# A change to a kernel

A Trainium2 kernel in Tile for eight cores. Each change is traced through the code before it is run; then its result is given, and at the end why.

## The inputs

From the reference program:

~~~python
kernel_name = 'mk_sandwich_d1_jaxref_r8_e53ea6'
~~~

The reference program's inputs, by name, type and shape, before any split over the cores:

~~~text
L0_attn_x: bfloat16 [8, 1024, 128]
L0_attn_Wq: bfloat16 [1024, 128]
L0_attn_Wk: bfloat16 [1024, 128]
L0_attn_Wv: bfloat16 [2048, 128]
L0_attn_Wb: bfloat16 [16, 128]
L0_attn_Wa: bfloat16 [16, 128]
L0_attn_A_log: bfloat16 [16]
L0_attn_dt_bias: bfloat16 [16]
L0_attn_Wo: bfloat16 [128, 2048]
L0_attn_conv_q: bfloat16 [1024, 4]
L0_attn_conv_k: bfloat16 [1024, 4]
L0_attn_conv_v: bfloat16 [2048, 4]
L0_ffn_W_r: bfloat16 [128, 128]
L0_ffn_W_k: bfloat16 [128, 128]
L0_ffn_W_v: bfloat16 [128, 128]
L0_ffn_mu_r: bfloat16 [128]
L0_ffn_mu_k: bfloat16 [128]
~~~

## The kernel

This version passes the check below. Lines that stand in the diff are not repeated here, as marked.

~~~python
import concourse.bass as bass
import concourse.tile as tile
from concourse import mybir
from concourse.masks import make_identity
F32 = mybir.dt.float32
BF = mybir.dt.bfloat16
I32 = mybir.dt.int32
ALU = mybir.AluOpType
ACTF = mybir.ActivationFunctionType
AX = mybir.AxisListType
T = 1024
NCH = 16
# ... lines 13 to 24 stand in the diff
        tc.sbuf_pool(name="work", bufs=2) as wp,
        tc.psum_pool(name="ps", bufs=1) as pp,
    ):
        BUFS = {"f": 2, "s": 2, "o": 2, "p": 2}
# ... lines 29 to 35 stand in the diff
            y = wp.tile(shape, F32, name="rs_y", tag="rs_y%d" % shape[1])
            t = wp.tile(shape, F32, name="rs_t", tag="rs_t%d" % shape[1])
            V.tensor_scalar(y[:].bitcast(I32), x.bitcast(I32), 1, -1, ALU.logical_shift_right, ALU.bitwise_xor)
            V.tensor_scalar_add_int(y[:].bitcast(I32), y[:].bitcast(I32), 0x5F3759DF + 1)
            for it in range(iters):
                V.scalar_tensor_tensor(t[:], x, -0.5, y[:], ALU.mult, ALU.mult)
                V.tensor_tensor(t[:], t[:], y[:], ALU.mult)
                o = out if it == iters - 1 else y[:]
                V.scalar_tensor_tensor(o, t[:], 1.5, y[:], ALU.add, ALU.mult)
        ident = cp.tile([128, 128], BF, name="ident")
        make_identity(nc, ident[:])
        xs = cp.tile([128, NT, 128], BF, name="xs")
        SP.dma_start(out=xs[:], in_=ins["L0_attn_x"][0].rearrange("(n p) d -> p n d", p=128))
        cv = cp.tile([128, 32, 4], BF, name="cv")
        for nm, o, n in (("k", 0, 8), ("q", 8, 8), ("v", 16, 16)):
            SP.dma_start(out=cv[:, o:o + n, :], in_=ins["L0_attn_conv_" + nm][:, :].rearrange("(n p) j -> p n j", p=128))
        wab = cp.tile([48, 128], BF, name="wab")
        V.memset(wab[:], 0.0)
        SP.dma_start(out=wab[0:16, :], in_=ins["L0_attn_Wa"][:, :])
        SP.dma_start(out=wab[32:48, :], in_=ins["L0_attn_Wb"][:, :])
        alog = cp.tile([16, 2], BF, name="alog")
        SP.dma_start(out=alog[:, 0:1], in_=ins["L0_attn_A_log"][:].unsqueeze(1))
        SP.dma_start(out=alog[:, 1:2], in_=ins["L0_attn_dt_bias"][:].unsqueeze(1))
        fraw = cp.tile([128, 3, 128], BF, name="fraw")
        mu = cp.tile([128, 2], BF, name="mu")
        for j, nm in enumerate(("r", "k", "v")):
            SP.dma_start(out=fraw[:, j, :], in_=ins["L0_ffn_W_" + nm][:, :])
        for j, nm in enumerate(("r", "k")):
            SP.dma_start(out=mu[:, j:j + 1], in_=ins["L0_ffn_mu_" + nm][:].unsqueeze(1))
        xT = cp.tile([128, 3 + T], BF, name="xT")
        G.memset(xT[:, 0:3], 0.0)
        st = wp.tile([128, NT, 6], F32, name="st", bufs=1)
        mv = wp.tile([128, NT, 2], F32, name="mv", bufs=1)
        for n in range(NT):
            V.bn_stats(st[:, n, :], xs[:, n, :])
            V.bn_aggr(mv[:, n, :], st[:, n, :])
        ve = wp.tile([128, NT], F32, name="ve", bufs=1)
        rstd = wp.tile([128, NT], F32, name="rstd", bufs=1)
        V.tensor_scalar(ve[:], mv[:, :, 1], 1e-5, None, ALU.add)
        rsqrt(rstd[:], ve[:], [128, NT])
        xn = wp.tile([128, NT, 128], BF, name="xn", tag="t2", bufs=2)
        for n in range(NT):
            V.tensor_scalar(xn[:, n, :], xs[:, n, :], mv[:, n, 0:1], rstd[:, n:n + 1], ALU.subtract, ALU.mult)
        pt = ps1(BF)
# ... lines 80 to 86 stand in the diff
            ident[:, 0:64].unsqueeze(1).to_broadcast([128, 8, 64]),
            ident[:, 64:128].unsqueeze(1).to_broadcast([128, 8, 64]),
            ALU.add,
        )
        neg64 = cp.tile([128, 64], BF, name="neg64")
        V.tensor_scalar(neg64[:], identT[:, 0, :], -1.0, None, ALU.mult)
        two64 = cp.tile([128, 64], BF, name="two64")
        V.tensor_scalar(two64[:], identT[:, 0, :], 2.0, None, ALU.mult)
        ones1 = cp.tile([128, 1], BF, name="ones1")
        V.memset(ones1[:], 1.0)
        bones = cp.tile([128, 2], BF, name="bones")
        V.memset(bones[:], 0.0)
        V.memset(bones[0:64, 0:1], 1.0)
        V.memset(bones[64:128, 1:2], 1.0)
        selA = cp.tile([128, 8, 128], BF, name="selA")
        selG = cp.tile([128, 8, 128], BF, name="selG")
        idA = wp.tile([128, 16], BF, name="idA", bufs=1)
        V.tensor_tensor(idA[:], ident[:, 0:16], ident[:, 32:48], ALU.add)
        for hh in range(2):
            V.tensor_copy(selA[:, :, hh * 64:(hh + 1) * 64],
                          idA[:, hh * 8:hh * 8 + 8].unsqueeze(2).to_broadcast([128, 8, 64]))
            V.tensor_copy(selG[:, :, hh * 64:(hh + 1) * 64],
                          ident[:, 64 + hh * 8:64 + hh * 8 + 8].unsqueeze(2).to_broadcast([128, 8, 64]))
        wT = [None] * 4
        def prep(g):
            nm, base, runs = (("k", 0, ((0, 8),)), ("q", 8, ((0, 8),)), ("v", 16, ((0, 4), (8, 4))), ("v", 16, ((4, 4), (12, 4))))[g]
            wraw = bp.tile([128, 8, 128], BF, name="wraw", tag="wraw", bufs=1)
            src = ins["L0_attn_W" + nm][:, :].rearrange("(n p) d -> p n d", p=128)
            q = 0
# ... lines 116 to 128 stand in the diff
                p = ps1(BF, tag="p" if g else None)
                for t in range(8):
                    PE.transpose(p[:, t * 128:(t + 1) * 128], ws[:, t, :], ident[:])
                if g == 1:
# ... lines 133 to 139 stand in the diff
        V.tensor_copy(wabT[:], pw[:, 0:48])
        cs = cp.tile([48, 4], F32, name="cs")
        V.memset(cs[:, 0:1], -1.0)
        V.memset(cs[:, 1:2], 0.0)
        V.memset(cs[:, 2:3], -0.5)
        V.memset(cs[:, 3:4], 0.34657359)
        V.memset(cs[0:16, 0:1], 1.0)
        V.memset(cs[0:16, 3:4], 0.0)
        V.tensor_copy(cs[0:16, 1:2], alog[:, 1:2])
        gbuf = bp.tile([48, 2, T], F32, name="gbuf", tag="F")
        gbuf2 = bp.tile([48, 2, T], F32, name="gbuf2", tag="D")
        sp = gbuf[:, 0, :]
        for s in range(2):
            pab = ps1()
            PE.matmul(pab[0:48, :], wabT[:], xT[:, 3 + s * 512:3 + (s + 1) * 512], start=True, stop=True)
            A.activation(sp[:, s * 512:(s + 1) * 512], pab[0:48, :], ACTF.Softplus, bias=cs[:, 1:2], scale=cs[:, 0:1])
        ea = cp.tile([16, 1], F32, name="ea")
        A.activation(ea[:], alog[:, 0:1], ACTF.Exp)
        V.tensor_scalar(cs[0:16, 2:3], ea[:], -1.0, None, ALU.mult)
        ex = gbuf[:, 1, :]
        A.activation(ex, sp, ACTF.Exp, bias=cs[:, 3:4], scale=cs[:, 2:3])
        rows = cp.tile([128, T], BF, name="rows")
        G.memset(rows[:], 0.0)
        V.tensor_scalar(rows[96:112, :], ex[32:48, :], 1e-18, None, ALU.max)
        ares = gbuf[0:16, 0, :]
        V.tensor_copy(rows[0:16, :], ex[0:16, :])
        V.tensor_tensor(ares, ex[0:16, :], rows[0:16, :], ALU.subtract)
        V.tensor_copy(rows[32:48, :], ares)
        c0 = lambda ap: ap.rearrange("p (c s) -> p c s", s=64)[:, :, 0:1]
        b0 = gbuf2[0:16, 0, :]
        V.memset(b0, 0.0)
        V.tensor_copy(c0(b0), c0(ex[0:16, :]))
        V.memset(c0(rows[0:16, :]), 0.0)
        V.memset(c0(rows[32:48, :]), 0.0)
        V.memset(c0(ex[0:16, :]), 0.0)
# ... lines 175 to 181 stand in the diff
                for q, base in ((0, 64), (1, 96)):
                    PE.matmul(ptk[hh * 64:(hh + 1) * 64, c * 16 + q * 8:c * 16 + q * 8 + 8],
                              rows[:, c * 64:(c + 1) * 64], ident[:, base + hh * 8:base + hh * 8 + 8], start=True, stop=True)
        tok = cp.tile([128, NCH, 2, 8], F32, name="tok")
        V.tensor_copy(tok[:], ptk[:, 0:256].rearrange("p (c q i) -> p c q i", q=2, i=8))
        sbG = cp.tile([128, NCH, 8], F32, name="sbG")
# ... lines 188 to 198 stand in the diff
                PE.matmul(p[:], selA[:, i, :], rows[:, s * 512:(s + 1) * 512], start=True, stop=True)
                V.tensor_tensor_scan(f512(DM[:, i, c8, :]), p[:], identT[:].rearrange("p c t -> p (c t)"), 0.0, ALU.mult, ALU.add)
        kt = bp.tile([128, NCH, 8, 64], BF, name="kt", tag="A")
        KT = bp.tile([128, 8, NCH, 64], BF, name="KT", tag="B")
        NTt = bp.tile([128, 8, NCH, 64], BF, name="NTt", tag="D")
        nk2 = cp.tile([128, NCH, 8], F32, name="nk2")
        sig = cp.tile([128, NCH, 8], F32, name="sig")
# ... lines 206 to 226 stand in the diff
            for c2 in range(s * 4, s * 4 + 4):
                p = ps1(BF)
                for cc in range(2):
                    c = c2 * 2 + cc
                    (V if cc else G).tensor_tensor(kt[:, c], kt[:, c], sig[:, c, :].unsqueeze(2).to_broadcast([128, 8, 64]), ALU.mult)
                    for i in range(8):
                        for hh in range(2):
                            h = slice(hh * 64, hh * 64 + 64)
                            PE.transpose(p[h, cc * 512 + i * 64:cc * 512 + (i + 1) * 64], kt[h, c, i, :], ident[h, hh * 64:hh * 64 + 64])
# ... lines 236 to 244 stand in the diff
                    for hh in range(2):
                        h = slice(hh * 64, hh * 64 + 64)
                        PE.matmul(pk[h, c * 64:(c + 1) * 64], KT[h, i, s * 8 + c, :], KT[h, i, s * 8 + c, :], start=True, stop=True)
                V.tensor_tensor(f512(NTt[:, i, c8, :]), pk[:], dneg[:], ALU.mult)
                if i % 2:
                    A.copy(ntm[:, :, i * 8:(i + 1) * 8], NTt[:, i, c8].rearrange("p c t -> p t c"))
                else:
                    G.tensor_copy(ntm[:, :, i * 8:(i + 1) * 8], NTt[:, i, c8].rearrange("p c t -> p t c"))
            Tu = cp.tile([128, 32 * 66], BF, name="Tu%d" % s)
            Tu4 = Tu[:, 0:2048].rearrange("p (t s b) -> p t s b", t=32, b=2)
            Tus[s] = Tu4
            for sb in range(2):
                for tg in range(2):
                    p = ps1()
                    for t in range(16):
                        for hh in range(2):
                            h = slice(hh * 64, hh * 64 + 64)
# ... lines 262 to 283 stand in the diff
        GQ = QT
        nq = cp.tile([128, NT, 16], F32, name="nq")
        VV = bp.tile([128, NCH, 8, 128], BF, name="VV", tag="VV")
        def qproj(s):
            for i in range(8):
                p = ps1(tag="p")
                for j in range(4):
                    PE.matmul(p[:], wT[1][:, j, i * 128:(i + 1) * 128],
                              xT[:, s * 512 + j:s * 512 + j + 512], start=(j == 0), stop=(j == 3))
                A.activation(f512(QT[:, i, s * 8:(s + 1) * 8, :]), p[:], ACTF.Silu)
        def vproj(b, s):
            for c in range(s * 8, s * 8 + 8):
                p = ps1(tag="p")
                for j in range(4):
                    for hh in range(2):
                        PE.matmul(p[hh * 64:(hh + 1) * 64, :], xT[:, c * 64 + j:c * 64 + j + 64],
                                  wT[2 + b][:, j, hh * 512:(hh + 1) * 512], start=(j == 0), stop=(j == 3))
                A.activation(VV[:, c, b * 4:(b + 1) * 4, :].rearrange("p i d -> p (i d)"), p[:], ACTF.Silu)
# ... lines 302 to 328 stand in the diff
            PE.matmul(pg[:, i * 16:(i + 1) * 16], selG[:, i, :],
                      rows[:].rearrange("k (c s) -> k c s", s=64)[:, :, 63], start=True, stop=True)
# ... lines 331 to 364 stand in the diff
                                PE.matmul(p[h, t * 64:(t + 1) * 64], P[h, tg * 8 + t, :, :].rearrange("p a b -> p (a b)"), identT[h, 0, :], start=True, stop=True)
                        o = dst[:, :, sb * 32 + tg * 8:sb * 32 + tg * 8 + 8].rearrange("p u t -> p t u")
                        iv = p[:].rearrange("p (t u) -> p t u", t=8)
                        if tg % 2 == 0:
# ... lines 369 to 378 stand in the diff
                for c in range(8):
# ... lines 380 to 388 stand in the diff
                for c in range(8):
                    for hh in range(2):
                        h = slice(hh * 64, hh * 64 + 64)
# ... lines 392 to 451 stand in the diff
                for i in ir:
                    for hh in range(2):
                        h = slice(hh * 64, hh * 64 + 64)
                        PE.matmul(pu[h, (i % 4) * 128:(i % 4 + 1) * 128], TT[h, i, c, :], VV[h, c, i, :], start=(i % 4 == 0), stop=(c == 0), skip_group_check=True)
                if c > 0:
                    for i in ir:
# ... lines 458 to 523 stand in the diff
            PE.matmul(pr[:, 0:128], cur, fT[:, 0, :], start=True, stop=False)
# ... lines 525 to 562 stand in the diff
~~~

## The check

Each version is built for the chip and then run in the instruction-level simulator with its race detector on. The run must end, and the outputs must be finite and agree with the reference within bounds. A version can fail by a data race, a semaphore race, a deadlock, NaN or inf, wrong values, a read of memory that it has not written, or a refusal by the build. The simulator fills memory that was never written with NaN and refuses most reads of bytes that still belong to an earlier tile. Tile gives a tile its slot at its first write; tiles of one tag take their slots in the order in which the code first writes them, while other ready work may be reordered; a deadlock over slots is found when the kernel is built.

## Change 1, to the kernel above

~~~diff
--- before.py
+++ after.py
@@ -13,12 +13,9 @@
 NT = 8
 def input_shard_spec():
     return {"L0_attn_x": (("core_a", "core_b", "hbm"), None, None)}
-def kernel(tc, ins, outs, dbg=None, gather=True):
+def kernel(tc, ins, outs):
     nc = tc.nc
     V, A, G, PE, SP = nc.vector, nc.scalar, nc.gpsimd, nc.tensor, nc.sync
-    def D(name, ap):
-        if dbg is not None:
-            dbg(name, ap)
     with (
         tc.sbuf_pool(name="const", bufs=1) as cp,
         tc.sbuf_pool(name="big", bufs=1) as bp,
@@ -29,7 +26,7 @@
         rot = [0]
         def ps1(dt=F32, tag=None, name="b1"):
             if tag is None:
-                tag = "fso"[rot[0] % 3]
+                tag = "fo"[rot[0] % 2]
                 rot[0] += 1
             return pp.tile([128, 512 if dt == F32 else 1024], dt, tag=tag, bufs=BUFS[tag], name=name)
         def rsqrt(out, x, shape, iters=2):
@@ -80,7 +77,6 @@
         for n in range(NT):
             PE.transpose(pt[:, n * 128:(n + 1) * 128], xn[:, n, :], ident[:])
         A.copy(xT[:, 3:3 + T], pt[:])
-        D("xT", xT[:])
         identT = cp.tile([128, 8, 64], BF, name="identT")
         V.tensor_tensor(
             identT[:],
@@ -116,13 +112,13 @@
             for (o, n) in runs:
                 A.dma_start(out=wraw[:, q:q + n, :], in_=src[:, o:o + n, :])
                 q += n
-            w = bp.tile([128, 4, 1024], BF, name="wT%d" % g, tag="w", bufs=2)
+            w = bp.tile([128, 4, 1024], BF, name="wT%d" % g, tag=("P" if g == 2 else "w"), bufs=(1 if g == 2 else 2))
             wT[g] = w
             for j in range(4):
                 ws = wp.tile([128, 8, 128], BF, name="ws", tag="t2", bufs=2)
                 q = 0
                 for (o, n) in runs:
-                    V.tensor_tensor(
+                    (G if g else V).tensor_tensor(
                         ws[:, q:q + n, :], wraw[:, q:q + n, :],
                         cv[:, base + o:base + o + n, j:j + 1].to_broadcast([128, n, 128]), ALU.mult)
                     q += n
@@ -133,7 +129,6 @@
                     A.copy(w[:, j, :].rearrange("d (i h x) -> d h i x", h=2, x=64), p[:].rearrange("d (h i x) -> d h i x", h=2, i=8))
                 else:
                     A.copy(w[:, j, :], p[:])
-        prep(0)
         pw = ps1(BF)
         PE.transpose(pw[:, 0:48], wab[:], ident[0:48, 0:48])
         wabT = cp.tile([128, 48], BF, name="wabT")
@@ -175,7 +170,6 @@
         gr = gbuf2[0:16, 1, :]
         V.tensor_tensor_scan(gr, ex[0:16, :], b0, 0.0, ALU.mult, ALU.add)
         V.tensor_copy(rows[64:80, :], gr)
-        D("rows", rows[:])
         ptk = ps1()
         for c in range(NCH):
             for hh in range(2):
@@ -188,11 +182,11 @@
         V.tensor_tensor(sbG[:], tok[:, :, 0, :], tok[:, :, 1, :], ALU.mult)
         rb = cp.tile([128, 8, NCH], F32, name="rb")
         V.reciprocal(rb[:], tok[:, :, 1, :].rearrange("p c i -> p i c"))
-        D("tok", tok[:])
+        prep(0)
         DM = bp.tile([128, 8, NCH, 64], BF, name="DM", tag="C")
         d63 = cp.tile([128, 8, NCH], BF, name="d63")
         f512 = lambda ap: ap.rearrange("p c t -> p (c t)")
-        for s in range(2):
+        def dmat(s):
             for i in range(8):
                 c8 = slice(s * 8, s * 8 + 8)
                 p = ps1()
@@ -206,21 +200,22 @@
         Tus = [None, None]
         def kproj(s):
             for c in range(s * 8, s * 8 + 8):
-                p = ps1()
+                p = ps1(tag="s")
                 for j in range(4):
                     for hh in range(2):
                         PE.matmul(p[hh * 64:(hh + 1) * 64, :], xT[:, c * 64 + j:c * 64 + j + 64],
                                   wT[0][:, j, hh * 512:(hh + 1) * 512], start=(j == 0), stop=(j == 3))
                 A.activation(kt[:, c].rearrange("p i d -> p (i d)"), p[:], ACTF.Silu)
-                sq = wp.tile([128, 8, 64], BF, name="sq", tag="kn", bufs=3)
+                sq = wp.tile([128, 8, 64], BF, name="sq", tag="kn", bufs=4)
                 if c % 2:
                     A.activation(sq[:], kt[:, c], ACTF.Square)
                 else:
                     G.tensor_tensor(sq[:], kt[:, c], kt[:, c], ALU.mult)
                 V.tensor_reduce(nk2[:, c, :], sq[:], AX.X, ALU.add)
+        def knorm(s):
             c8 = slice(s * 8, s * 8 + 8)
-            nkc = wp.tile([128, 64], F32, name="nkc")
-            rk = wp.tile([128, 64], F32, name="rk")
+            nkc = wp.tile([128, 64], F32, name="nkc", bufs=1)
+            rk = wp.tile([128, 64], F32, name="rk", bufs=1)
             V.tensor_scalar(nkc[:], nk2[:, c8, :].rearrange("p c i -> p (c i)"), 1e-12, None, ALU.max)
             rsqrt(rk[:], nkc[:], [128, 64])
             V.tensor_tensor(sig[:, c8, :], rk[:].rearrange("p (c i) -> p c i", i=8), tok[:, c8, 1, :], ALU.mult)
@@ -236,9 +231,9 @@
                 A.copy(KT[:, :, c2 * 2:c2 * 2 + 2, :], p[:].rearrange("p (c i s) -> p i c s", c=2, i=8))
         def nmat(s):
             c8 = slice(s * 8, s * 8 + 8)
-            ntm = bp.tile([128, 64, 64], BF, name="ntm", tag=("E0", "P")[s])
+            ntm = bp.tile([128, 64, 64], BF, name="ntm", tag="E0")
             for i in range(8):
-                dneg = wp.tile([128, 512], BF, name="dneg", tag="kn", bufs=3)
+                dneg = wp.tile([128, 512], BF, name="dneg", tag="kn", bufs=4)
                 V.tensor_tensor(dneg[:], identT[:].rearrange("p c t -> p (c t)"), f512(DM[:, i, c8, :]), ALU.subtract)
                 pk = ps1()
                 for c in range(8):
@@ -262,22 +257,49 @@
                             PE.matmul(p[h, t * 32:(t + 1) * 32], ntm[h, sb * 32 + tg * 16 + t, :], identT[h, 0, sb * 32:sb * 32 + 32], start=True, stop=True)
                     A.copy(Tu4[:, tg * 16:(tg + 1) * 16, :, sb], p[:].rearrange("p (t s) -> p t s", t=16))
             V.memset(Tu[:].rearrange("p (k r) -> p k r", r=66)[:, :, 0:2], 1.0)
-        def subst(s):
-            Tu4 = Tus[s]
+        def subst():
             for j in range(1, 31):
                 n = 31 - j
-                tmp = wp.tile([128, 240 * 2], BF, name="tmp", bufs=1)
-                tv = tmp[:, 0:n * j * 2].rearrange("p (t s b) -> p t s b", t=n, b=2)
-                V.tensor_tensor(
-                    tv, Tu4[:, j + 1:32, j:j + 1, :].to_broadcast([128, n, j, 2]),
-                    Tu4[:, j:j + 1, 0:j, :].to_broadcast([128, n, j, 2]), ALU.mult)
-                V.tensor_tensor(Tu4[:, j + 1:32, 0:j, :], Tu4[:, j + 1:32, 0:j, :], tv, ALU.add)
+                tvs = []
+                for s in range(2):
+                    tmp = wp.tile([128, 512], BF, name="tmp%d" % s, tag="kn", bufs=4)
+                    tv = tmp[:, 0:n * j * 2].rearrange("p (t s b) -> p t s b", t=n, b=2)
+                    tvs.append(tv)
+                    V.tensor_tensor(
+                        tv, Tus[s][:, j + 1:32, j:j + 1, :].to_broadcast([128, n, j, 2]),
+                        Tus[s][:, j:j + 1, 0:j, :].to_broadcast([128, n, j, 2]), ALU.mult)
+                for s in range(2):
+                    V.tensor_tensor(Tus[s][:, j + 1:32, 0:j, :], Tus[s][:, j + 1:32, 0:j, :], tvs[s], ALU.add)
+        woT = cp.tile([128, 16, 128], BF, name="woT")
+        woraw = bp.tile([128, 16, 128], BF, name="woraw", tag="P")
+        SP.dma_start(out=woraw[:], in_=ins["L0_attn_Wo"][:, :].rearrange("m (h v) -> m h v", h=16))
+        for g in range(2):
+            p = ps1(BF, tag="p")
+            for h in range(8):
+                PE.transpose(p[:, h * 128:(h + 1) * 128], woraw[:, g * 8 + h, :], ident[:])
+            A.copy(woT[:, g * 8:(g + 1) * 8, :].rearrange("p h m -> p (h m)"), p[:])
+        pf = ps1(BF, tag="p")
+        for j in range(3):
+            PE.transpose(pf[:, j * 128:(j + 1) * 128], fraw[:, j, :], ident[:])
+        fT = cp.tile([128, 5, 128], BF, name="fT")
+        V.tensor_scalar(fT[:, 4, :], pf[:, 256:384], 0.5, None, ALU.mult)
+        muf = cp.tile([128, 2, 2], F32, name="muf")
+        V.tensor_copy(muf[:, :, 0], mu[:])
+        V.tensor_scalar(muf[:, :, 1], mu[:], -1.0, 1.0, ALU.mult, ALU.add)
+        for j in range(2):
+            for q in range(2):
+                V.tensor_scalar(fT[:, j * 2 + q, :], pf[:, j * 128:(j + 1) * 128], muf[:, j, q:q + 1], None, ALU.mult)
+        dmat(0)
         kproj(0)
+        knorm(0)
+        kproj(1)
         nmat(0)
-        kproj(1)
+        knorm(1)
+        dmat(1)
         V.tensor_copy(d63[:], DM[:, :, :, 63])
         nmat(1)
-        subst(0)
+        with tc.high_priority(offset=3000):
+            subst()
         prep(1)
         QT = bp.tile([128, 8, NCH, 64], BF, name="QT", tag="F")
         MT = DM
@@ -302,27 +324,30 @@
         def mmat(s):
             c8 = slice(s * 8, s * 8 + 8)
             n4 = slice(s * 4, s * 4 + 4)
-            pq = ps1(tag="p")
+            pq = ps1(tag="s")
             for i in range(8):
-                sqq = wp.tile([128, 512], BF, name="sqq", tag="sqq", bufs=1)
-                qt = f512(QT[:, i, c8, :])
-                G.tensor_tensor(sqq[:], qt, qt, ALU.mult)
+                sqq = wp.tile([128, 512], BF, name="sqq", tag="mq", bufs=2)
+                A.activation(sqq[:], f512(QT[:, i, c8, :]), ACTF.Square)
                 for n in range(4):
                     PE.matmul(pq[:, n * 16 + i * 2:n * 16 + i * 2 + 2], sqq[:, n * 128:(n + 1) * 128], bones[:], start=True, stop=True)
             V.tensor_scalar(nq[:, n4].rearrange("p n (h i) -> p n i h", h=2), pq[:, 0:64].rearrange("p (n i h) -> p n i h", n=4, h=2),
                             1e-12, 1e-6, ALU.max, ALU.mult)
             for i in range(8):
-                pk = ps1(tag="p")
+                pk = ps1(tag="s")
                 for c in range(8):
                     for hh in range(2):
                         h = slice(hh * 64, hh * 64 + 64)
                         PE.matmul(pk[h, c * 64:(c + 1) * 64], KT[h, i, s * 8 + c, :], QT[h, i, s * 8 + c, :], start=True, stop=True)
                 dm = f512(DM[:, i, c8, :])
-                V.tensor_tensor(dm, pk[:], dm, ALU.mult)
-                pg = ps1(tag="p")
+                mk = wp.tile([128, 512], BF, name="mk", tag="mq", bufs=2)
+                A.copy(mk[:], pk[:])
+                (V if s else G).tensor_tensor(dm, mk[:], dm, ALU.mult)
+                pg = ps1(tag="s")
                 PE.matmul(pg[:], selG[:, i, :], rows[:, s * 512:(s + 1) * 512], start=True, stop=True)
                 qt = f512(QT[:, i, c8, :])
-                V.tensor_tensor(qt, pg[:], qt, ALU.mult)
+                mg = wp.tile([128, 512], BF, name="mg", tag="mq", bufs=2)
+                A.copy(mg[:], pg[:])
+                (V if s else G).tensor_tensor(qt, mg[:], qt, ALU.mult)
         GC = cp.tile([128, 8, NCH], F32, name="GC")
         pg = ps1()
         for i in range(8):
@@ -331,34 +356,36 @@
         V.tensor_copy(GC[:].rearrange("p i c -> p (i c)"), pg[:, 0:128])
         qproj(0)
         qproj(1)
+        prep(2)
         mmat(0)
-        prep(2)
         vproj(0, 0)
+        vproj(0, 1)
+        mmat(1)
         prep(3)
         vproj(1, 0)
-        mmat(1)
-        D("DM", DM[:])
         TT = NTt
         WN0 = bp.tile([128, 64, 64], BF, name="WN0", tag="E0")
         TdTs = bp.tile([128, 2, 64, 64], BF, name="TdT", tag="B")
         WNs = [WN0[:], TdTs[:, 1]]
-        def inverse(s):
+        PP = [None]
+        f512 = lambda ap: ap.rearrange("p c t -> p (c t)")
+        def relayout(s):
             Tu4 = Tus[s]
-            Td = WNs[s]
-            TdT = TdTs[:, 0]
+            if PP[0] is None:
+                PP[0] = bp.tile([128, 2, 32, 2, 32], BF, name="P", tag="P")
+                for sb in range(2):
+                    G.memset(PP[0][:, sb, :, 1 - sb, :], 0.0)
             for q in range(2):
-                dst = Td if q else TdT
-                PP = bp.tile([128, 2, 32, 2, 32], BF, name="P", tag="P")
+                dst = WNs[s] if q else TdTs[:, 0]
                 for sb in range(2):
-                    P = PP[:, sb]
-                    G.memset(P[:, :, 1 - sb, :], 0.0)
+                    P = PP[0][:, sb]
                     iv = Tu4[:, :, :, sb]
                     if q == 1:
                         V.tensor_copy(P[:, :, sb, :], iv.rearrange("p t s -> p s t"))
                     else:
                         A.copy(P[:, :, sb, :], iv)
                     for tg in range(4):
-                        p = ps1(tag="f" if s else "f")
+                        p = ps1(tag="f")
                         for t in range(8):
                             for hh in range(2):
                                 h = slice(hh * 64, hh * 64 + 64)
@@ -369,10 +396,17 @@
                             A.copy(o, iv)
                         else:
                             V.tensor_copy(o, iv)
+                        if tg % 2:
+                            yield
+        def newton(s):
+            Td = WNs[s]
+            TdT = TdTs[:, 0]
             c8 = slice(s * 8, s * 8 + 8)
             for i in range(8):
                 u8 = slice(i * 8, i * 8 + 8)
-                pm = ps1(tag="f" if s else "f")
+                kw = wp.tile([128, 8, 64], BF, name="kw", tag="kn", bufs=4)
+                G.tensor_tensor(kw[:], kt[:, c8, i, :], sbG[:, c8, i:i + 1].to_broadcast([128, 8, 64]), ALU.mult)
+                pm = ps1(tag="f")
                 for hh in range(2):
                     h = slice(hh * 64, hh * 64 + 64)
                     PE.matmul(pm[h, :], neg64[h, :], f512(Td[h, u8, :]), start=True, stop=False, skip_group_check=True)
@@ -380,9 +414,10 @@
                     for hh in range(2):
                         h = slice(hh * 64, hh * 64 + 64)
                         PE.matmul(pm[h, c * 64:(c + 1) * 64], NTt[h, i, s * 8 + c, :], Td[h, i * 8 + c, :], start=False, stop=True, skip_group_check=True)
-                mp = wp.tile([128, 8, 64], BF, name="mp", tag="iv", bufs=3)
+                mp = wp.tile([128, 8, 64], BF, name="mp", tag="kn", bufs=4)
                 A.copy(f512(mp[:]), pm[:])
-                pm2 = ps1(tag="f" if s else "f")
+                yield
+                pm2 = ps1(tag="f")
                 for hh in range(2):
                     h = slice(hh * 64, hh * 64 + 64)
                     PE.matmul(pm2[h, :], two64[h, :], f512(TdT[h, u8, :]), start=True, stop=False, skip_group_check=True)
@@ -392,60 +427,37 @@
                         PE.matmul(pm2[h, c * 64:(c + 1) * 64], mp[h, c, :], TdT[h, i * 8 + c, :], start=False, stop=True, skip_group_check=True)
                 V.tensor_tensor(TT[:, i, c8, :], pm2[:].rearrange("p (c t) -> p c t", c=8),
                                 rb[:, i, c8].unsqueeze(2).to_broadcast([128, 8, 64]), ALU.mult)
-                kw = wp.tile([128, 8, 64], BF, name="kw", tag="iv", bufs=3)
-                G.tensor_tensor(kw[:], kt[:, c8, i, :], sbG[:, c8, i:i + 1].to_broadcast([128, 8, 64]), ALU.mult)
-                pm3 = ps1(tag="f" if s else "f")
+                yield
+                pm3 = ps1(tag="f")
                 for c in range(8):
                     for hh in range(2):
                         h = slice(hh * 64, hh * 64 + 64)
                         PE.matmul(pm3[h, c * 64:(c + 1) * 64], kw[h, c, :], TT[h, i, s * 8 + c, :], start=True, stop=True)
                 A.mul(f512(WNs[s][:, u8, :]), pm3[:], -1.0)
-        inverse(0)
-        subst(1)
-        vproj(0, 1)
+                yield
+        for _ in relayout(0):
+            pass
+        for _ in newton(0):
+            pass
         vproj(1, 1)
-        woT = cp.tile([128, 16, 128], BF, name="woT")
-        woraw = bp.tile([128, 16, 128], BF, name="woraw", tag="P")
-        SP.dma_start(out=woraw[:], in_=ins["L0_attn_Wo"][:, :].rearrange("m (h v) -> m h v", h=16))
-        for g in range(2):
-            p = ps1(BF)
-            for h in range(8):
-                PE.transpose(p[:, h * 128:(h + 1) * 128], woraw[:, g * 8 + h, :], ident[:])
-            A.copy(woT[:, g * 8:(g + 1) * 8, :].rearrange("p h m -> p (h m)"), p[:])
-        pf = ps1(BF)
-        for j in range(3):
-            PE.transpose(pf[:, j * 128:(j + 1) * 128], fraw[:, j, :], ident[:])
-        fT = cp.tile([128, 5, 128], BF, name="fT")
-        V.tensor_copy(fT[:, 4, :], pf[:, 256:384])
-        muf = cp.tile([128, 2, 2], F32, name="muf")
-        V.tensor_copy(muf[:, :, 0], mu[:])
-        V.tensor_scalar(muf[:, :, 1], mu[:], -1.0, 1.0, ALU.mult, ALU.add)
-        for j in range(2):
-            for q in range(2):
-                V.tensor_scalar(fT[:, j * 2 + q, :], pf[:, j * 128:(j + 1) * 128], muf[:, j, q:q + 1], None, ALU.mult)
         zT = xT[:, 2:3 + T]
         yout = xs
         mhalf = cp.tile([128, 16], F32, name="mhalf")
         V.memset(mhalf[:], -0.5)
-        def ln(out, x, tag):
-            s6 = wp.tile([128, 6], F32, name="s6")
-            m2 = wp.tile([128, 2], F32, name="m2")
-            V.bn_stats(s6[:], x)
-            V.bn_aggr(m2[:], s6[:])
-            v1 = wp.tile([128, 1], F32, name="v1")
-            r1 = wp.tile([128, 1], F32, name="r1")
-            V.tensor_scalar(v1[:], m2[:, 1:2], 1e-5, None, ALU.add)
-            G.tensor_tensor(r1[:], v1[:], mhalf[:, 0:1], ALU.pow)
-            V.tensor_scalar(out, x, m2[:, 0:1], r1[:], ALU.subtract, ALU.mult)
         S = [None, None]
-        def chunk(c, OT):
-            cc = c % 2
-            k2 = wp.tile([128, 8, 64], BF, name="k2", tag="k2", bufs=2)
-            G.tensor_tensor(k2[:], kt[:, c], d63[:, :, c:c + 1].to_broadcast([128, 8, 64]), ALU.mult)
+        Us = [None, None]
+        oos = [None] * NT
+        st_ = [dict() for _ in range(NT)]
+        small = lambda nm, w=1: wp.tile([128, w], F32, name=nm, bufs=3)
+        def k2scale(c, eng):
+            eng.tensor_tensor(kt[:, c], kt[:, c], d63[:, :, c:c + 1].to_broadcast([128, 8, 64]), ALU.mult)
+        def mkdg(c):
+            dg = wp.tile([128, 8, 64], BF, name="dg", tag="sd", bufs=3)
+            G.tensor_tensor(dg[:], identT[:], GC[:, :, c:c + 1].to_broadcast([128, 8, 64]), ALU.mult)
+            return dg
+        def cA(c):
             WN = WNs[c // 8]
-            Us = []
-            hp = tc.high_priority(offset=3000)
-            hp.__enter__()
+            nU = [None, None]
             for g in range(2):
                 ir = range(g * 4, g * 4 + 4)
                 pu = ps1(tag="s")
@@ -458,66 +470,106 @@
                         for hh in range(2):
                             h = slice(hh * 64, hh * 64 + 64)
                             PE.matmul(pu[h, (i % 4) * 128:(i % 4 + 1) * 128], WN[h, i * 8 + c % 8, :], S[g][h, i % 4, :], start=False, stop=True, skip_group_check=True)
-                U = wp.tile([128, 4, 128], BF, name="U", tag="U", bufs=4)
-                Us.append(U)
-                A.copy(U[:].rearrange("p i d -> p (i d)"), pu[:])
+                nU[g] = wp.tile([128, 4, 128], BF, name="U", tag="U", bufs=4)
+                A.copy(nU[g][:].rearrange("p i d -> p (i d)"), pu[:])
+            return nU
+        def cB(c, U, dg):
             Sn = [None, None]
-            if c < NCH - 1:
-                for g in range(2):
-                    ir = range(g * 4, g * 4 + 4)
-                    Sn[g] = wp.tile([128, 4, 128], BF, name="S", tag="S", bufs=4)
-                    pn = ps1(tag="s")
+            pns = [None, None]
+            for g in range(2):
+                ir = range(g * 4, g * 4 + 4)
+                Sn[g] = wp.tile([128, 4, 128], BF, name="S", tag="S", bufs=4)
+                pn = ps1(tag="s")
+                if c > 0:
                     for i in ir:
                         for hh in range(2):
                             h = slice(hh * 64, hh * 64 + 64)
-                            PE.matmul(pn[h, (i % 4) * 128:(i % 4 + 1) * 128], k2[h, i, :], Us[g][h, i % 4, :], start=True, stop=True)
-                    if c == 0:
-                        V.tensor_copy(Sn[g][:].rearrange("p i d -> p (i d)"), pn[:])
-                    else:
-                        sd = wp.tile([128, 4, 128], BF, name="sd", tag="sd", bufs=2)
-                        G.tensor_tensor(sd[:], S[g][:], GC[:, g * 4:g * 4 + 4, c:c + 1].to_broadcast([128, 4, 128]), ALU.mult)
-                        V.tensor_tensor(Sn[g][:].rearrange("p i d -> p (i d)"), pn[:], sd[:].rearrange("p i d -> p (i d)"), ALU.add)
-            hp.__exit__(None, None, None)
+                            PE.matmul(pn[h, (i % 4) * 128:(i % 4 + 1) * 128], dg[h, i, :], S[g][h, i % 4, :], start=(i % 4 == 0), stop=False, skip_group_check=True)
+                for i in ir:
+                    for hh in range(2):
+                        h = slice(hh * 64, hh * 64 + 64)
+                        PE.matmul(pn[h, (i % 4) * 128:(i % 4 + 1) * 128], kt[h, c, i, :], U[g][h, i % 4, :], start=(c == 0 and i % 4 == 0), stop=True, skip_group_check=True)
+                if g:
+                    A.copy(Sn[g][:].rearrange("p i d -> p (i d)"), pn[:])
+                else:
+                    V.tensor_copy(Sn[g][:].rearrange("p i d -> p (i d)"), pn[:])
+            return Sn
+        def cO(c, U, S):
+            n, cc = c // 2, c % 2
+            if cc == 0:
+                oos[n] = bp.tile([128, 2, 16, 128], BF, name="oo", tag="w", bufs=2)
             for hh in range(2):
                 h = slice(hh * 64, hh * 64 + 64)
-                po = ps1(tag="o")
+                po = ps1(tag="p")
                 for i in range(8):
-                    PE.matmul(po[:, i * 64:(i + 1) * 64], Us[i // 4][h, i % 4, :], MT[h, i, c, :], start=(i == 0), stop=(c == 0), skip_group_check=True)
+                    PE.matmul(po[:, i * 64:(i + 1) * 64], U[i // 4][h, i % 4, :], MT[h, i, c, :], start=(i == 0), stop=(c == 0), skip_group_check=True)
                 if c > 0:
                     for i in range(8):
                         PE.matmul(po[:, i * 64:(i + 1) * 64], S[i // 4][h, i % 4, :], GQ[h, i, c, :], start=False, stop=True, skip_group_check=True)
-                A.copy(OT[:, hh * 8:(hh + 1) * 8, cc * 64:(cc + 1) * 64], po[:].rearrange("p (i t) -> p i t", i=8))
-            S[:] = Sn
-        def epilogue(n, oo):
-            OT = oo[:, 0]
-            osq = oo[:, 1]
-            V.tensor_tensor(osq, OT, OT, ALU.mult)
+                A.copy(oos[n][:, 0, hh * 8:(hh + 1) * 8, cc * 64:(cc + 1) * 64], po[:].rearrange("p (i t) -> p i t", i=8))
+        def stats(n, x, key):
+            s6 = small("s6", 6)
+            m2 = small("m2" + key, 2)
+            V.bn_stats(s6[:], x)
+            V.bn_aggr(m2[:], s6[:])
+            v1 = small("v1")
+            V.tensor_scalar(v1[:], m2[:, 1:2], 1e-5, None, ALU.add)
+            r1 = small("r1" + key)
+            nm = small("nm" + key)
+            G.tensor_tensor(r1[:], v1[:], mhalf[:, 0:1], ALU.pow)
+            G.scalar_tensor_tensor(nm[:], m2[:, 0:1], -1.0, r1[:], ALU.mult, ALU.mult) if False else G.tensor_tensor(nm[:], m2[:, 0:1], r1[:], ALU.mult)
+            st_[n][key] = (r1, nm)
+        def epi(n):
+            oo = oos[n]
+            OT, osq, ry = oo[:, 0], oo[:, 1], oo[:, 1]
+            w = lambda nm, dt=F32, bufs=2: wp.tile([128, 128], dt, name=nm, bufs=bufs)
+            A.activation(osq, OT, ACTF.Square)
+            yield
             pss = ps1(tag="o")
             for h in range(16):
                 PE.matmul(pss[:, h:h + 1], osq[:, h, :], ones1[:], start=True, stop=True)
-            rr = wp.tile([128, 16], F32, name="rr")
-            ms = wp.tile([128, 16], F32, name="ms")
+            yield
+            rr = small("rr", 16)
+            ms = small("ms", 16)
             V.scalar_tensor_tensor(ms[:], pss[:, 0:16], 1.0 / 128, nq[:, n, :], ALU.mult, ALU.add)
-            G.tensor_tensor(rr[:], ms[:], mhalf[:], ALU.pow)
-            ry = oo[:, 1]
+            rsqrt(rr[:], ms[:], [128, 16])
+            yield
+            yield
             for g in range(4):
-                py = ps1(tag="o")
+                py = ps1(tag="o" if (g % 2 == 0 or n < 3) else "f")
                 for q in range(4):
                     PE.matmul(py[:, q * 128:(q + 1) * 128], OT[:, g * 4 + q, :], woT[:, g * 4 + q, :], start=True, stop=True)
-                V.tensor_tensor(ry[:, g * 4:(g + 1) * 4, :], py[:].rearrange("p (q m) -> p q m", q=4),
-                                rr[:, g * 4:(g + 1) * 4].unsqueeze(2).to_broadcast([128, 4, 128]), ALU.mult)
+                if g == 3:
+                    for q in range(4):
+                        A.activation(ry[:, g * 4 + q, :], py[:, q * 128:(q + 1) * 128], ACTF.Copy, scale=rr[:, g * 4 + q:g * 4 + q + 1])
+                else:
+                    V.tensor_tensor(ry[:, g * 4:(g + 1) * 4, :], py[:].rearrange("p (q m) -> p q m", q=4),
+                                    rr[:, g * 4:(g + 1) * 4].unsqueeze(2).to_broadcast([128, 4, 128]), ALU.mult)
+            yield
             pa = ps1(tag="o")
             for h in range(16):
                 PE.matmul(pa[:, 0:128], ident[:], ry[:, h, :], start=(h == 0), stop=(h == 15))
-            at = wp.tile([128, 128], F32, name="at", tag="f5", bufs=4)
-            ln(at[:], pa[:, 0:128], "a")
-            x1 = wp.tile([128, 128], F32, name="x1")
-            V.tensor_tensor(x1[:], at[:], xs[:, n, :], ALU.add)
-            z = wp.tile([128, 128], BF, name="z")
-            ln(z[:], x1[:], "b")
+            pas = w("pas")
+            A.copy(pas[:], pa[:, 0:128])
+            yield
+            stats(n, pas[:], "a")
+            yield
+            yield
+            r1, nm = st_[n]["a"]
+            x1 = w("x1", bufs=3)
+            V.tensor_scalar(pas[:], pas[:], r1[:], nm[:], ALU.mult, ALU.subtract)
+            V.tensor_tensor(x1[:], pas[:], xs[:, n, :], ALU.add)
+            stats(n, x1[:], "b")
+            yield
+            yield
+            r1, nm = st_[n]["b"]
+            z = w("z", BF)
+            V.tensor_scalar(z[:], x1[:], r1[:], nm[:], ALU.mult, ALU.subtract)
+            yield
             pz = ps1(BF, tag="o")
             PE.transpose(pz[:, 0:128], z[:], ident[:])
             A.copy(zT[:, 1 + n * 128:1 + (n + 1) * 128], pz[:, 0:128])
+            yield
             cur = zT[:, 1 + n * 128:1 + (n + 1) * 128]
             prv = zT[:, n * 128:(n + 1) * 128]
             pr = ps1(tag="o")
@@ -525,38 +577,108 @@
             PE.matmul(pr[:, 0:128], prv, fT[:, 1, :], start=False, stop=True)
             PE.matmul(pr[:, 128:256], fT[:, 2, :], cur, start=True, stop=False)
             PE.matmul(pr[:, 128:256], fT[:, 3, :], prv, start=False, stop=True)
-            th = wp.tile([128, 128], F32, name="th", tag="f5", bufs=4)
+            th = w("th")
             A.activation(th[:], pr[:, 0:128], ACTF.Tanh, scale=0.5)
-            kr = wp.tile([128, 128], F32, name="kr", tag="f5", bufs=4)
+            yield
+            ka = w("ka", BF)
+            kr = w("kr", bufs=1)
             V.tensor_scalar(kr[:], pr[:, 128:256], 0.0, None, ALU.max)
-            ka = wp.tile([128, 128], BF, name="ka")
             V.tensor_tensor(ka[:], kr[:], kr[:], ALU.mult)
+            yield
             pv = ps1(tag="o")
             PE.matmul(pv[:, 0:128], ka[:], fT[:, 4, :], start=True, stop=True)
-            th2 = wp.tile([128, 128], F32, name="th2", tag="f5", bufs=4)
-            V.tensor_scalar(th2[:], th[:], 0.5, 0.5, ALU.mult, ALU.add)
-            ff = wp.tile([128, 128], F32, name="ff", tag="f5", bufs=4)
-            V.tensor_tensor(ff[:], pv[:, 0:128], th2[:], ALU.mult)
-            fl = wp.tile([128, 128], F32, name="fl", tag="f5", bufs=4)
-            ln(fl[:], ff[:], "c")
-            V.tensor_tensor(yout[:, n, :], fl[:], x1[:], ALU.add)
-        prev = None
-        for n in range(NT):
-            oo = bp.tile([128, 2, 16, 128], BF, name="oo", tag="w", bufs=2)
-            for cc in range(2):
-                chunk(n * 2 + cc, oo[:, 0])
-            if prev is not None:
-                epilogue(*prev)
-            prev = (n, oo)
-            if n == 0:
-                inverse(1)
-        epilogue(*prev)
-        D("yout", yout[:])
-        if gather:
-            every = bp.tile([128, 8, NT * 128], BF, name="every", tag="VV")
-            with tc.collective(replica_groups=[list(range(8))], shared_outs=[every[:]], sems=1) as cc_:
-                (recv,) = cc_.sems
-                cc_.remote_dma_broadcast_einops(every[:], yout[:].rearrange("p n d -> p (n d)"), remote_sem=recv, repeat="R p f -> S p R f")
-                cc_.wait_inc(recv, 16, acquire=[every[:]])
+            yield
+            ff = w("ff")
+            V.scalar_tensor_tensor(ff[:], th[:], 1.0, pv[:, 0:128], ALU.add, ALU.mult)
+            stats(n, ff[:], "c")
+            yield
+            r1, nm = st_[n]["c"]
+            V.tensor_scalar(ff[:], ff[:], r1[:], nm[:], ALU.mult, ALU.subtract)
+            V.tensor_tensor(yout[:, n, :], ff[:], x1[:], ALU.add)
+        for c in range(8):
+            k2scale(c, V)
+        ET = mybir.EngineType
+        inv1 = iter(())
+        def inv_gen():
+            yield from relayout(1)
+            yield from newton(1)
+        live = []
+        done = set()
+        pieces = [([0, 1], "A"), ([2, 3], "A"), ([4, 5, 6], "B"), ([7], "B")]
+        views = []
+        coll = [None]
+        sent = [0, 0]
+        def open_gather():
+            if True:
+                evA = bp.tile([128, 2, 8, 256], BF, name="evA", tag="P")
+                evB = bp.tile([128, 4096], BF, name="evB", tag="E0")
+                views.extend([evA[:, 0], evA[:, 1], evB[:, 0:3072].rearrange("p (r f) -> p r f", r=8),
+                              evB[:, 3072:4096].rearrange("p (r f) -> p r f", r=8)])
+                coll[0] = tc.collective(replica_groups=[list(range(8))], shared_outs=[evA[:], evB[:]], sems=4)
+                coll.append(coll[0].__enter__())
+        def flush():
+            if coll[0] is None:
+                return
+            cc_ = coll[1]
+            while sent[0] < 4 and all(n in done for n in pieces[sent[0]][0]):
+                ns = pieces[sent[0]][0]
+                cc_.remote_dma_broadcast_einops(views[sent[0]], yout[:, ns[0]:ns[-1] + 1, :].rearrange("p n d -> p (n d)"),
+                                                remote_sem=cc_.sems[sent[0]], repeat="R p f -> S p R f")
+                sent[0] += 1
+        def recv(k):
+            cc_ = coll[1]
+            ns, ev = pieces[k][0], views[k]
+            cc_.wait_inc(cc_.sems[k], 16, acquire=[ev])
             for b in range(8):
-                SP.dma_start(out=outs[0][b].rearrange("(n p) d -> p n d", p=128), in_=every[:, b, :].rearrange("p (n d) -> p n d", n=NT))
+                SP.dma_start(out=outs[0][b].rearrange("(n p) d -> p n d", p=128)[:, ns[0]:ns[-1] + 1, :],
+                             in_=ev[:, b, :].rearrange("p (n d) -> p n d", n=len(ns)))
+        def step_epis():
+            for n, g in list(live):
+                if next(g, "end") == "end":
+                    live.remove((n, g))
+                    done.add(n)
+            flush()
+            while coll[0] is not None and sent[1] < sent[0] - 1:
+                recv(sent[1])
+                sent[1] += 1
+        with tc.manual_schedule(engines={ET.PE, ET.Activation, ET.DVE, ET.Pool}):
+            inv1 = inv_gen()
+            prevU = None
+            dgs = {1: mkdg(1)}
+            for c in range(NCH):
+                Sold = list(S)
+                U = cA(c)
+                if c + 2 < NCH - 1:
+                    dgs[c + 2] = mkdg(c + 2)
+                if c < 8:
+                    for _ in range(2):
+                        next(inv1, None)
+                step_epis()
+                if prevU is not None:
+                    cO(c - 1, *prevU)
+                if c < NCH - 1:
+                    S[:] = cB(c, U, dgs.get(c))
+                if prevU is not None and c % 2 == 0:
+                    live.append((c // 2 - 1, epi(c // 2 - 1)))
+                step_epis()
+                if c < 8:
+                    for _ in range(2):
+                        next(inv1, None)
+                if c == 7:
+                    for _ in inv1:
+                        pass
+                if c >= 7 and c < 15:
+                    k2scale(c + 1, G)
+                if c == 8:
+                    open_gather()
+                prevU = (U, Sold)
+            cO(15, *prevU)
+            step_epis()
+            live.append((7, epi(7)))
+            while live:
+                step_epis()
+            if coll[0] is not None:
+                while sent[1] < 4:
+                    recv(sent[1])
+                    sent[1] += 1
+                coll[0].__exit__(None, None, None)
~~~

### Trace

1. Hunks in order.
 - `kernel(tc, ins, outs)`: drops `dbg`, `gather` and `D`.
 - `ps1`: rotation narrows to tags "f" and "o".
 - `prep`: wT2 moves to tag "P"; multiplies go to Pool for g>0. `prep(0)` moves after `rb`.
 - `dmat`, `kproj`, `knorm` split; `kproj` uses "s"; tag "kn" gets bufs 4; `ntm` is always in "E0".
 - `subst()` does both halves in "kn" tiles; woT, fT, muf move up, with fT[4] halved.
 - `mmat`: copies PSUM through "mq" tiles; Pool or VectorE multiplies.
 - `inverse` becomes generators `relayout` and `newton`, one PP tile.
 - The chunk becomes `cA`, `cB`, `cO`; decay goes through a diagonal matmul; kt is scaled in place.
 - `epi` is a generator; gather goes in four pieces into evA ("P") and evB ("E0"), under `manual_schedule`.

2. PSUM space. `BUFS` has f, s, o, p at 2 each: 8 banks, unchanged. Every `ps1` tag is one of these four. That closes.

3. Does any "P" tile get its slot while an earlier reader is still to come in the code? Order of first writes: woraw, wT2, PP, evA. woraw is read only by the transposes right after its DMA. wT2 is read by `vproj(0, 0)` and `vproj(0, 1)`, both before `relayout(0)`; `vproj(1, 1)` uses wT3. PP serves `relayout(0)` and `relayout(1)`; the latter is over before `for _ in inv1` at c=7, and evA opens at c=8. Sizes: wT2 4·1024·2 = 8192 B, PP 2·32·2·32·2 = 8192 B, evA 2·8·256·2 = 8192 B. No overlap.

4. "E0": ntm(0), ntm(1), WN0, evB, each 8192 B. WN0 is read by `cA(c)` for c up to 7; `open_gather` follows `cA(8)`, which uses WNs[1]. "B": KT (16384 B) is last read in `mmat(1)`, before TdTs. "w": wT0 is finished with `kproj(1)` before `prep(3)`; wT1 with `qproj(1)`; oo 0 and oo 1 come after `vproj(1, 1)`. All in order.

5. PP is zeroed only once. The zero blocks are `[:, sb, :, 1 - sb, :]`; data goes to `P[:, :, sb, :]` only. So the zeros survive the four fills, and no unwritten byte is read.

6. In-place scaling of kt: could `kw` read scaled data? `newton(0)` reads kt chunks 0 to 7 and ends before `k2scale(c, V)` for c<8. `newton(1)` reads 8 to 15; its yields are 8 in relayout plus 24, and 4 `next` calls per c for 8 trips give 32, with the rest drained at c=7. `k2scale(8, G)` comes after that drain, and `k2scale(15, G)` at c=14. `cB(8)` at c=8 reads the scaled chunk. d63 is copied after `dmat(1)` and before `mmat` overwrites DM. Closed by the drain line.

7. Is the state update still right? dg is identT times GC, so each half is diag(GC), and lhsT.T @ rhs gives GC·S. For c>0 the dg matmul at i%4==0 has start, which clears the bank in that half's quadrants; i%4 = 1..3 find clear bits and overwrite; the kt matmuls then add. The PSUM page of the Trainium skill states exactly this idiom: one `first_mm`, disjoint columns. For c=0 the kt matmul itself has start at i%4==0. Rounding GC to bf16 costs nothing more: `selG` selects it from `rows`, which is bf16 already.

8. Chain slots, with engines in code order. U, 4 slots: at `cA(c)` U(c-1) is still owed to `cO(c-1)`, while U(c-2) was read by `cO(c-2)` in trip c-1; 2+2 = 4. S, 4 slots: at `cB(c)` the state of c is live for `cO(c)`, while the older one was read by `cO(c-1)` just above. dg, 3 slots: c=0 holds 1 and 2, c=1 adds 3, c=2 adds 4 after `cB(1)` read 1. c=12 makes 14, the last used. No cycle.

9. oo, 2 slots, is the tightest. oos[n+2] is first written in `cO(2n+4)`, in trip 2n+5. `epi(n)` is appended in trip 2n+2: segment 1 runs there, 2 and 3 in trip 2n+3, 4 and 5 in 2n+4, and 6 in the first `step_epis` of 2n+5. Segment 6 holds the `pa` matmuls, the last readers of ry. That call stands before `cO(c - 1, *prevU)`. So the slot frees in time; n=5 with `cO(14)` at c=15 is the last case.

10. "o", 2 slots, with epilogues four steps apart. Held across segments: pss 2→3, pr 13→14, pv 15→16. When one is at 13, a younger one is at 5: pr keeps a slot and the py tiles take the other one by one. Slots come from a free pool, so py need not wait for pr. At 15 and 3: pv allocates while pss still holds; that is two, then segment 3 frees pss. At 14 the older reads pr before segment 6 and 2 allocate. At 16 pv is read before pz of segment 12. Never three.

11. Other epilogue tiles: x1 (3) lives 9→17, and the epilogue two later writes at that step after the older one, since `live` is oldest first. pas 6→9, th 13→16, ff 16→17 fit 2; kr with one slot stays within segment 14. r1 and nm live two steps with 3 slots.

12. Arithmetic. Sigmoid is 0.5·(tanh(x/2)+1); the 0.5 is in fT[4], and `ff` is (th+1)·pv. Layer norm x·r1 − mean·r1 matches `ALU.mult, ALU.subtract` with nm = mean·r1. rsqrt replaces pow on ms, two Newton steps. `prv` needs the last column of chunk n-1, written in that epilogue's segment 12, before this one's 13; zT overwrites xT only after `vproj(1, 1)`.

13. Operand legality: the Pool operands ws, mk, mg, dm, kw, kt, dg and the small tiles are all in SBUF. pg and pk leave PSUM through `A.copy` first. `ACTF.Copy` takes a per-partition scale; the ScalarE page gives scale as a pointer operand. `tmp` needs at most 16·15·2 = 480 of 512 columns.

14. SBUF: removed iv 3072, k2 2048, f5 2048, tmp 960, nkc/rk 512; added kn 1024, mq 1024, sd 1024, pas/th/ff 3072, x1 512, kr 512 and about 1.2 KiB of small tiles. Growth is near zero.

15. Gather: piece widths 256, 256, 384, 128 match views 8·256, 8·256, 3072, 1024. Each piece has its own semaphore, `cc_.sems[k]`, wait 16 as before. `flush` sends piece k only when its epilogues are in `done`; `recv(k)` follows the core's own send k, so no cross-core cycle forms. yout rows are not rewritten after the send. How the collective orders slot reuse with remote writers is not printed; the Trainium skill does not say.

16. No fault was found. The riskiest access is the reuse of the oo slot in `cO`, closed by the `step_epis()` before `cO(c - 1, *prevU)`; next is the remote write into evB, closed by opening at c == 8. A pass is forecast, with a build deadlock in the manual order as the residual risk.

Verdict before the run: it passes the check (chance of passing: 79 in 100).

### Result

The version passed the check.

## Why change 1 passed

A near version deadlocked:

~~~text
concourse.bass_interp.DeadlockException: Deadlock detected!
Tile oo_4819 (needed by I-4837, InstTensorCopy from kernel.py::516) is waiting for a slot of tag 'w' of pool 'big' (bufs=2); all of that tag's slots are held by oo_3967, oo_4376.
Tile dg_5218 (needed by I-5219, InstTensorTensor from kernel.py::463) is waiting for a slot of tag 'sd' of pool 'work' (bufs=2); all of that tag's slots are held by dg_4746, dg_4973.
Tile b1_4954 (needed by I-4955, InstMatmult from kernel.py::474) is waiting for a slot of tag 's' of pool 'ps' (bufs=2); all of that tag's slots are held by b1_4876, b1_4935.
[cut]
~~~

From that version to this one (the hunks that bear on the fault; 11 others are left out):

~~~diff
--- before.py
+++ after.py
@@ -460,5 +453,5 @@
             eng.tensor_tensor(kt[:, c], kt[:, c], d63[:, :, c:c + 1].to_broadcast([128, 8, 64]), ALU.mult)
         def mkdg(c):
-            dg = wp.tile([128, 8, 64], BF, name="dg", tag="sd", bufs=2)
+            dg = wp.tile([128, 8, 64], BF, name="dg", tag="sd", bufs=3)
             G.tensor_tensor(dg[:], identT[:], GC[:, :, c:c + 1].to_broadcast([128, 8, 64]), ALU.mult)
             return dg
@@ -531,13 +524,15 @@
             OT, osq, ry = oo[:, 0], oo[:, 1], oo[:, 1]
             w = lambda nm, dt=F32, bufs=2: wp.tile([128, 128], dt, name=nm, bufs=bufs)
-            V.tensor_tensor(osq, OT, OT, ALU.mult)
+            A.activation(osq, OT, ACTF.Square)
             yield
             pss = ps1(tag="o")
             for h in range(16):
                 PE.matmul(pss[:, h:h + 1], osq[:, h, :], ones1[:], start=True, stop=True)
+            yield
             rr = small("rr", 16)
             ms = small("ms", 16)
             V.scalar_tensor_tensor(ms[:], pss[:, 0:16], 1.0 / 128, nq[:, n, :], ALU.mult, ALU.add)
-            G.tensor_tensor(rr[:], ms[:], mhalf[:], ALU.pow)
+            rsqrt(rr[:], ms[:], [128, 16])
+            yield
             yield
             for g in range(4):
@@ -604,17 +604,51 @@
             yield from newton(1)
         live = []
+        done = set()
+        pieces = [([0, 1], "A"), ([2, 3], "A"), ([4, 5, 6], "B"), ([7], "B")]
+        views = []
+        coll = [None]
+        sent = [0, 0]
+        def open_gather():
+            if True:
+                evA = bp.tile([128, 2, 8, 256], BF, name="evA", tag="P")
+                evB = bp.tile([128, 4096], BF, name="evB", tag="E0")
+                views.extend([evA[:, 0], evA[:, 1], evB[:, 0:3072].rearrange("p (r f) -> p r f", r=8),
+                              evB[:, 3072:4096].rearrange("p (r f) -> p r f", r=8)])
+                coll[0] = tc.collective(replica_groups=[list(range(8))], shared_outs=[evA[:], evB[:]], sems=4)
+                coll.append(coll[0].__enter__())
+        def flush():
+            if coll[0] is None:
+                return
+            cc_ = coll[1]
+            while sent[0] < 4 and all(n in done for n in pieces[sent[0]][0]):
+                ns = pieces[sent[0]][0]
+                cc_.remote_dma_broadcast_einops(views[sent[0]], yout[:, ns[0]:ns[-1] + 1, :].rearrange("p n d -> p (n d)"),
+                                                remote_sem=cc_.sems[sent[0]], repeat="R p f -> S p R f")
+                sent[0] += 1
+        def recv(k):
+            cc_ = coll[1]
+            ns, ev = pieces[k][0], views[k]
+            cc_.wait_inc(cc_.sems[k], 16, acquire=[ev])
+            for b in range(8):
+                SP.dma_start(out=outs[0][b].rearrange("(n p) d -> p n d", p=128)[:, ns[0]:ns[-1] + 1, :],
+                             in_=ev[:, b, :].rearrange("p (n d) -> p n d", n=len(ns)))
         def step_epis():
-            for g in list(live):
+            for n, g in list(live):
                 if next(g, "end") == "end":
-                    live.remove(g)
-        with tc.manual_schedule(engines={ET.PE, ET.Activation}):
+                    live.remove((n, g))
+                    done.add(n)
+            flush()
+            while coll[0] is not None and sent[1] < sent[0] - 1:
+                recv(sent[1])
+                sent[1] += 1
+        with tc.manual_schedule(engines={ET.PE, ET.Activation, ET.DVE, ET.Pool}):
             inv1 = inv_gen()
             prevU = None
-            dgs = {}
+            dgs = {1: mkdg(1)}
             for c in range(NCH):
                 Sold = list(S)
                 U = cA(c)
-                if 0 < c + 1 < NCH - 1:
-                    dgs[c + 1] = mkdg(c + 1)
+                if c + 2 < NCH - 1:
+                    dgs[c + 2] = mkdg(c + 2)
                 if c < 8:
                     for _ in range(2):
@@ -623,8 +657,9 @@
                 if prevU is not None:
                     cO(c - 1, *prevU)
-                    if c % 2 == 0:
-                        live.append(epi(c // 2 - 1))
                 if c < NCH - 1:
                     S[:] = cB(c, U, dgs.get(c))
+                if prevU is not None and c % 2 == 0:
+                    live.append((c // 2 - 1, epi(c // 2 - 1)))
+                step_epis()
                 if c < 8:
                     for _ in range(2):
~~~

The tightest place is tag `w`, two slots for `oo`. `oos[n+2]` is first written by the `A.copy` in `cO(2n+4)`, trip 2n+5; its slot frees only after `epi(n)`'s `pa` matmuls read `ry`. Here `live.append` is followed by a second `step_epis()` after `cB`. Segment 1 runs in trip 2n+2, two more in each following trip, so segment 6 (`pa`) runs in trip 2n+5, ahead of `cO`.

The near version has no `step_epis()` after the append. `pa`, its segment 4, falls in trip 2n+6, behind that copy. With PE and Activation held to code order (`manual_schedule`), the copy waits for a matmul that waits on copies queued behind it. The message fits: `oo_4819`, wanted by an InstTensorCopy, finds `oo_3967` and `oo_4376` holding `w` (likely chunk pairs 2, 0 and 1). `b1_4954` waits for `s`, whose holders likely await Activation copies queued behind the first. `dg_5218` is likely a consequence: two `sd` slots suffice for one tile made a trip ahead.

The deciding rule, slots plus code order, comes from the code and the message. The build stops there; no program exists.

On a chip. No chip run of this version is shown, and a pass in the simulator leaves that open.

The trace in hindsight. The forecast was right, and step 9 decided it: its recount of 6 segments against trip 2n+5 holds, the last case being `cO(14)` at c=15. Step 16 credits "the `step_epis()` before `cO(c - 1, *prevU)`" alone. The near version's single call per trip comes too late, so the call added after `cB` is needed as well, as step 9 counted. Steps 8 and 10 also recount: four U, four S, three dg, at most two `o` tiles. The pass settles those doubts for the simulator, and shows that the tiles of step 14 fit; it does not measure their growth. Step 15 left the builder's collective ordering open; `wait_inc` only declares a count, and the DMAs reading `ev` wait for it.

To carry over. When generator pieces are interleaved under a manual schedule, count in which trip the last reader of a rotating tile is issued. It must precede, on in-order engines, the first write that needs its slot, if it waits on that write or on work queued behind it.
